# A change to a kernel

A Trainium2 kernel in raw Bass. Each change is traced through the code before it is run; then its result is given, and at the end why.

## The inputs

The reference program's inputs, by name, type and shape:

~~~text
x: float32 [50000, 128]
src: int32 [12500]
dst: int32 [12500]
edge_type_16: int32 [12500]
edge_weight: float32 [12500]
L0_gnn_pool_w: float32 [128, 128]
L0_gnn_pool_b: float32 [128]
L0_gnn_ln_pool_g: float32 [128]
L0_gnn_ln_pool_b: float32 [128]
L0_gnn_final_w: float32 [256, 128]
L0_gnn_final_b: float32 [128]
L0_gnn_ln_final_g: float32 [128]
L0_gnn_ln_final_b: float32 [128]
L0_gnn_coeff_raw: float32 []
L1_gnn_weight: float32 [9, 128, 128]
L1_gnn_comp: float32 [16, 8]
L1_gnn_bias: float32 [128]
~~~

## The kernel

This version passes the check below. Parts that the changes do not touch are left out, as marked.

~~~python
from contextlib import ExitStack
from functools import partial
import concourse.bass as bass
from concourse import mybir
P = 128
CH = 4
SRC = CH
NB = 8
REL = 16
PARTS = 3
LN_EPS = 1e-5
SKIP = 1 << 20
SLOTS = 4
TYPE_TILES = 8
LINE_BLOCKS = 4
GATHER_SLOTS = 4
OUT_LAG = 5
UNIT = 4
LEAD = 5
PAIR = 2
LATE = 8
COEF_SLOTS = 3
MASK_TILES = 14
APART_TILES = 7
APART = -3.0e38
ALU = mybir.AluOpType
ACT = mybir.ActivationFunctionType
# ... lines 28 to 32 left out
AX_X = mybir.AxisListType.X
def need(eng, sem, count):
    if isinstance(count, int) and count <= 0:
        return
    eng.wait_ge(sem, count)
class Chain:
    def __init__(self, eng, sem):
        self.eng, self.sem, self.count = eng, sem, 0
    def mark(self, ins):
        ins.then_inc(self.sem, 1)
        self.count += 1
        return self.count
    def need(self, at):
        self.eng.wait_ge(self.sem, at)
    def link(self, ins):
        self.need(self.mark(ins))
def gnn_kernel(nc, x, src_cols, dst_cols, dst_next_cols, dst_rows, dst_prev_rows, type_line,
               weight_cols, pool_w, pool_b, ln_pool_g, ln_pool_b, final_w, final_b, ln_final_g, ln_final_b,
               coeff_raw, weight, comp, bias, out):
    N, D = x.shape
    TILES = src_cols.shape[1]
    EP = TILES * P
    ROWS = CH * P
    DENSE = -(-N // ROWS)
    TAIL = (N - (DENSE - 1) * ROWS) // CH
    EDGE = -(-TILES // CH)
    GROUPS = DENSE + EDGE
    LAST_TILES = TILES - (EDGE - 1) * CH
    PAIRS = TILES // PAIR
    BLOCKS = -(-TILES // TYPE_TILES)
    LINES = -(-BLOCKS // LINE_BLOCKS)
    LINE_STEP = EDGE // 6
    TYPE_STEP = GROUPS - 13
    EDGE_ORDER = DENSE + 6
    DEGREES = TYPE_STEP - 5
    assert TILES % MASK_TILES == 0
    assert DENSE == TILES and D == P and (N - (DENSE - 1) * ROWS) % CH == 0 and TILES % PAIR == 0
    LAST_A = GROUPS + 6
    UNITS = -(-TILES // UNIT)
    LAST_C = UNITS + 2
    x1_table = nc.dram_tensor("x1_table", [N + EP, D], F32).ap()
    mask_line = nc.dram_tensor("mask_line", [1, TILES * P], U8).ap()
    apart_line = nc.dram_tensor("apart_line", [1, TILES * P], BF16).ap()
    x_dst_table = nc.dram_tensor("x_dst_table", [P, TILES * D], F32).ap()
    coef_line = nc.dram_tensor("coef_line", [TILES, NB, P], F32).ap()
    with ExitStack() as ctx:
        def sb(name, shape, dt=F32):
            return ctx.enter_context(nc.sbuf_tensor(name, shape, dt))
        def sem(name):
            return ctx.enter_context(nc.semaphore(name))
# ... lines 83 to 85 left out
        w_cen = sb("w_cen", [P, 12, D])
# ... lines 87 to 90 left out
        pool_bias3 = sb("pool_bias3", [PARTS, D], BF16)
        edge_beta = sb("edge_beta", [P, 1])
        ones3 = sb("ones3", [PARTS, P], BF16)
# ... lines 94 to 121 left out
        x_dst = sb("x_dst", [P, SLOTS, D])
        xT = sb("xT", [P, 2, CH + 1, D])
        pooled = sb("pooled", [P, 2, D])
        work = sb("work", [P, 8 * CH, D])
        agg_now = sb("agg_now", [P, 2, CH, D])
        outb = sb("outb", [P, 2, CH, D])
        junk = sb("junk", [P, 2 * CH + 1, D], BF16)
        bn = sb("bn", [P, CH, 6])
        st = sb("st", [P, 8, 3 * CH + 1])
        power = sb("power", [P, 2, 2, 3 * CH + 1])
        agg_all = sb("agg_all", [P, EDGE * CH, D])
        y_root = sb("y_root", [P, EDGE * CH * D])
        w_raw = y_root[:, 0:12 * D].rearrange("p (w d) -> p w d", w=12)
        zero = pooled[:, 0, :]
        x1 = work[:, 0:2 * CH, :].rearrange("p (b c) d -> p b c d", b=2)
        x1T = work[:, 2 * CH:4 * CH, :].rearrange("p (b c) d -> p b c d", b=2)
# ... lines 138 to 141 left out
        line_rows = outb[0:TYPE_TILES * NB, :, :, :].rearrange("p b c d -> p b (c d)")
        def bias_rows(k, n):
            return y_root[0:PARTS, (12 + 2 * k) * D:(12 + 2 * k + n) * D].rearrange("p (v d) -> p v d", v=n)
        def bias_halves(k, n):
            return y_root[0:PARTS, (20 + k) * D:(20 + k) * D + n * D // 2].bitcast(BF16).rearrange("p (v d) -> p v d", v=n)
        gathered = rows[:, :, :, :].rearrange("p s c d -> p (s c) d")
        out_tiles = work[:, 2 * UNIT:2 * UNIT + SLOTS * UNIT, :]
        seg = agg_now[0:TILES, :, :, :].rearrange("p b c d -> p (b c) d")
        prod = agg_all[:, 0:2 * NB * UNIT, :].rearrange("p (b m t) d -> p b m t d", b=2, m=NB)
        sums = agg_now[:, :, 0:UNIT, :]
        y_rows = work[:, 0:2 * UNIT, :].rearrange("p (b t) d -> p b t d", b=2)
        ps = ctx.enter_context(nc.psum_tensor("ps", [P, 8, 512], F32))
        def banks(a, n):
            return ps[:, a:a + n, :].rearrange("p b n -> p (b n)")
        XT, H = banks(0, 2), [banks(2, 1), banks(3, 1)]
        VT, HE, PT = banks(4, 1), ps[:, 5, 0:D], ps[:, 5, D:2 * D]
        Y = [banks(6, 1), banks(7, 1)]
        HALF = NB // 2
        DT = banks(1, 1)
        GT, GX, MT, ST = banks(4, 1), [banks(k, 1) for k in (4, 5, 0, 1)], [banks(2, 1), banks(3, 1)], [banks(6, 1), banks(7, 1)]
        TY = banks(5, 1)
        names = ("first_in", "pool_in", "rest_in", "coeff_in", "e_weight_in", "vectors_in", "bases_in", "rows_of_dst_in", "index_in", "edges_in", "mask_made", "mask_stored",
                 "types_in", "comp_in", "types_cast", "types_t", "onehot_made", "onehot_pe", "onehot_copied", "line_pe", "line_made", "const_ready", "ident_ready", "scat_ready",
                 "setup_dve", "bases_dve", "base_sums", "bases_ready", "soft_dve", "soft_act", "pe_a", "act_a", "pe_b", "pe_e", "act_h", "dve_q", "act_q",
                 "dve_t", "dve_te", "pool_b", "apart_stored", "agg_ready", "act_e", "scaled", "e_ready", "dve_v", "dve_x", "act_x", "dve_o", "pe_c", "pe_cp", "act_c", "dve_scan", "pe_d",
                 "act_y", "act_o", "dve_own", "deg_dve", "deg_pe", "root_centred", "col_sums", "root_ready", "c_own", "pe_g", "act_g",
                 "dve_prod", "pe_m", "dve_y", "dve_sum", "pe_s", "dve_r", "act_r", "act_out")
        S = {n: sem(n) for n in names}
        def sems(name, n):
            return [sem(f"{name}{j}") for j in range(n)]
        rows_in, dst_in, src_in = sems("rows_in", SLOTS), sems("dst_in", SLOTS), sems("src_in", SLOTS)
        dst_stored = sems("dst_stored", SLOTS)
        x1_stored, x1_scattered, out_stored = sems("x1_stored", 2), sems("x1_scattered", LEAD), sems("out_stored", 2)
        x1_in, out_scattered = sems("x1_in", GATHER_SLOTS), sems("out_scattered", SLOTS)
        line_stored, coefs_in = sems("line_stored", LINES), sems("coefs_in", COEF_SLOTS)
        masks_in, apart_in = sems("masks_in", TILES // MASK_TILES), sems("apart_in", 2)
        full = (DENSE - 1) * ROWS
        x_groups, x1_groups, out_groups = (
            t[0:full, :].rearrange("(g p c) d -> g p (c d)", p=P, c=CH) for t in (x, x1_table, out))
        x_tail, x1_tail, out_tail = (t[full:N, :].rearrange("(p c) d -> p (c d)", c=CH) for t in (x, x1_table, out))
        W_TOP, W_POOL, W_BOT, W_ROOT, W_BASE = 0, 1, 2, 3, 4
        GAM_F, BET_F, GAM_P, BET_P = 3, 4, 5, 6
        N_CONST = 10
        X1_ACT = CH - 1
        def tiles_in(q):
            return min(UNIT, TILES - q * UNIT)
        def products_upto(q, h, j):
            pairs = tiles_in(q) // PAIR
            return q * (UNIT // PAIR) * 2 + h * pairs + j + 1
        def line_of(c, k):
            r, rest = divmod(c - TYPE_STEP - 2 - k, LINE_STEP)
            return r if rest == 0 and 0 <= r < LINES else None
        def blocks_of(r):
            return range(r * LINE_BLOCKS, min((r + 1) * LINE_BLOCKS, BLOCKS))
        def tiles_of(block):
            return min(TYPE_TILES, TILES - block * TYPE_TILES)
        RES, TOP, ROOT, EDG = 0, CH, 2 * CH, 3 * CH
        def cols(a, b):
            return slice(a * D, b * D)
        def is_group(c, k):
            return 0 <= c - k < GROUPS
        def is_dense(c, k):
            return 0 <= c - k < DENSE
        def is_tile(c, k):
            return 0 <= c - LATE - k < TILES
        def since(c, first, every):
            assert (c - first) % every == 0
            return (c - first) // every
        def x1_tile(g, m):
            return x1[:, g % 2, m, :] if g < DENSE else agg_all[:, (g - DENSE) * CH + m, :]
        block = ctx.enter_context(nc.Block(no_gpsimd_drain=True))
        @block.sync
        def _(sp):
            def load(c):
                g, slot = c, c % SLOTS
                flat = rows[:, slot, 0:CH, :].rearrange("p c d -> p (c d)")
                if c == DENSE - 1:
                    into, of = flat[0:TAIL], x_tail
                elif c < DENSE:
                    into, of = flat, x_groups[g]
                elif c == GROUPS - 1:
                    into, of = flat[:, 0:LAST_TILES * D], x_dst_table[:, (g - DENSE) * CH * D:TILES * D]
                else:
                    into, of = flat, x_dst_table[:, bass.ds((g - DENSE) * CH * D, CH * D)]
                sp.dma_start(into, of).then_inc(rows_in[slot], 16)
# ... lines 227 to 234 left out
            load(3)
            sp.dma_start(w_raw[:, W_POOL, :], pool_w).then_inc(S["pool_in"], 16)
            def apart_load(k):
                need(sp, S["dve_scan"], (k - 1) * APART_TILES)
                part = slice(k * APART_TILES * P, (k + 1) * APART_TILES * P)
                sp.dma_start(apart[:, k % 2, :], apart_line[:, part].broadcast_to([P, APART_TILES * P])) \
                    .then_inc(apart_in[k % 2], 16)
            def since_apart(c):
                k, rest = divmod(c - LATE - 6, APART_TILES)
                return k + 1 if rest == 0 and 0 <= k and (k + 1) * APART_TILES < TILES else None
            def coef_load(q):
                r = q * PAIR // (TYPE_TILES * LINE_BLOCKS)
                sp.wait_ge(line_stored[r], 16 * len(blocks_of(r)))
                used = q - COEF_SLOTS
                if used >= 0:
                    sp.wait_ge(S["dve_prod"], products_upto(used * PAIR // UNIT, 1, used % (UNIT // PAIR)))
                sp.dma_start(coefs[:, q % COEF_SLOTS, :, :, :].rearrange("p t b e -> p (t b e)"),
                             coef_line[q * PAIR:(q + 1) * PAIR].rearrange("(o t) b e -> o (t b e)", o=1)
                             .broadcast_to([P, PAIR * NB * P])).then_inc(coefs_in[q % COEF_SLOTS], 16)
# ... lines 254 to 322 left out
        def _(pool):
# ... lines 324 to 326 left out
            pool.memset(one[:, :], 1.0).then_inc(S["const_ready"], 1)
            pool.memset(ones3[:, :], 1.0).then_inc(S["const_ready"], 1)
            pool.memset(ones_sq[:, :], 1.0).then_inc(S["const_ready"], 1)
            pool.iota(part_id[:, :], [[0, 1]], base=0, channel_multiplier=1,
                      allow_small_or_imprecise_dtypes=True).then_inc(S["const_ready"], 1)
            pool.memset(agg_all[:, TILES:EDGE * CH, :], 0.0).then_inc(S["const_ready"], 1)
            pool.memset(carry[:, :, :], 0.0).then_inc(S["const_ready"], 1)
            pool.iota(spare_rows[:, :], [[P, TILES]], base=N, channel_multiplier=1).then_inc(S["const_ready"], 1)
            pool.memset(comp_blocks[:, :], 0.0).then_inc(S["const_ready"], 1)
            pool.iota(rel_row[:, :], [[1, REL]], base=0, channel_multiplier=0,
                      allow_small_or_imprecise_dtypes=True).then_inc(S["const_ready"], 1)
            pool.wait_ge(S["const_ready"], N_CONST)
            pool.affine_select(out=ident[:, :], in_=zero[:, :], compare_op=ALU.not_equal, fill=1.0, base=0,
# ... lines 340 to 342 left out
            def indirect(*args):
                return pool.indirect_dma_start(*args, bounds_check=last_node, oob_is_err=False)
            def by(columns, t):
                return bass.IndirectOffsetOnAxis(ap=columns[:, t:t + 1].bitcast(U32), axis=0)
            def gather(rows_of, table, columns, t):
                return pool.indirect_dma_start(rows_of, None, table, by(columns, t))
            def gather_src(t):
                slot = t % SLOTS
                gather(rows[:, slot, SRC, :], x[:, :], src_i, t).then_inc(src_in[slot], 16)
            def gather_dst(t):
                slot = t % SLOTS
                indirect(x_dst[:, slot, :], None, x[:, :], by(dst_i, t)).then_inc(dst_in[slot], 16)
            def scale_src(t):
                slot = t % SLOTS
                pool.wait_ge(src_in[slot], 16 * (t // SLOTS + 1))
                r = rows[:, slot, SRC, :]
                pool.tensor_tensor(r, r, e_scale[:, t:t + 1].broadcast_to([P, D]), ALU.mult).then_inc(S["scaled"], 1)
            def step(s):
# ... lines 361 to 380 left out
                if is_group(s, 4) and not is_dense(s, 4):
                    d = s - 4 - DENSE
                    n = LAST_TILES if s - 4 == GROUPS - 1 else CH
                    if d == 0:
                        pool.wait_ge(S["scat_ready"], 1)
                        for j in range(2):
                            pool.wait_ge(x1_stored[j], 16 * (DENSE // 2))
                    pool.wait_ge(S["act_x"], s - 3)
                    pool.wait_ge(S["dve_x"], s - 3)
                    for m in range(n):
                        pool.indirect_dma_start(x1_table[:, :], by(scat_x, d * CH + m), x1_tile(s - 4, m), None) \
                            .then_inc(x1_scattered[d % LEAD], 16)
            for s in range(LAST_A + 1):
                step(s)
            for j in range(LEAD):
                tiles = sum(min(CH, TILES - d * CH) for d in range(j, EDGE, LEAD))
                pool.wait_ge(x1_scattered[j], 16 * tiles)
            for j in range(2):
                pool.wait_ge(out_stored[j], 16 * (DENSE // 2))
            def gather_x1(q):
                slot = q % GATHER_SLOTS
                for n in range(tiles_in(q)):
                    gather(gathered[:, slot * UNIT + n, :], x1_table[0:N, :], src_i, q * UNIT + n) \
                        .then_inc(x1_in[slot], 16)
            for q in range(GATHER_SLOTS - 1):
                gather_x1(q)
            def step_c(s):
                ahead, done = s + GATHER_SLOTS - 1, s - OUT_LAG
                if ahead < UNITS:
                    need(pool, S["pe_g"], s)
                    gather_x1(ahead)
                if 0 <= done < UNITS:
                    pool.wait_ge(S["act_out"], done + 1)
                    for n in range(tiles_in(done)):
                        indirect(out[:, :], by(scat_i, done * UNIT + n), out_tiles[:, done % SLOTS * UNIT + n, :], None) \
                            .then_inc(out_scattered[done % SLOTS], 16)
# ... lines 417 to 421 left out
        def _(pe):
            pe.wait_ge(S["ident_ready"], 1)
            pe.wait_ge(S["const_ready"], N_CONST)
            def step(s):
# ... lines 426 to 429 left out
                def turned():
                    if is_group(c, 5):
                        pe.wait_ge(S["act_x"], s - 4)
                        pe.wait_ge(S["dve_x"], s - 4)
                        need(pe, S["act_c"], s - 5)
                        for m in range(CH):
                            last = pe.transpose(VT[:, cols(m, m + 1)], x1_tile(c - 5, m), ident[:, :])
                        last.then_inc(S["pe_c"], 1)
                def root_bias():
                    if is_group(c, 6):
                        if is_dense(c, 8):
                            pe.wait_ge(S["dve_o"], s - 7)
                        elif c >= 8:
                            pe.wait_ge(S["act_o"], s - 7 - DENSE)
                        pe.matmul(Y[b], ones3[:, :], root_bias3[:, :], start=True, stop=False, skip_group_check=True)
                def rooted():
                    if is_group(c, 6):
                        pe.wait_ge(S["act_c"], s - 5)
                        for m in range(CH):
                            last = pe.matmul(Y[b][:, cols(m, m + 1)], x1T[:, b, m, :], w_cen[:, W_ROOT, :],
                                             start=False, stop=True, skip_group_check=True)
                        last.then_inc(S["pe_d"], 1)
                def rows_turned():
                    if is_group(c, 0):
                        need(pe, S["act_a"], s)
                        pe.wait_ge(rows_in[slot], 16 * since(c + SLOTS, slot, SLOTS))
                        if is_tile(c, 0):
                            pe.wait_ge(S["scaled"], s + 1 - LATE)
                        for m in range(CH + 1 if is_tile(c, 0) else CH):
                            last = pe.transpose(XT[:, cols(m, m + 1)], rows[:, slot, m, :], ident[:, :])
                        last.then_inc(S["pe_a"], 1)
                def first_bias():
                    if c == 1:
                        pe.wait_ge(S["setup_dve"], 1)
                    if is_group(c, 1):
                        d = c - 1 - DENSE - LEAD
                        if d >= 0:
                            pe.wait_ge(x1_scattered[d % LEAD], 16 * CH * (d // LEAD + 1))
                        need(pe, S["dve_t"], s - 2)
                        if is_group(c, 3) and not is_dense(c, 3):
                            pe.wait_ge(S["dve_v"], s - 2)
                        pe.matmul(H[1 - b], ones3[:, :], bias3[:, :], start=True, stop=False, skip_group_check=True)
                def first_layer():
                    if is_group(c, 1):
                        pe.wait_ge(S["act_a"], s)
                        if not is_dense(c, 1):
                            pe.wait_ge(S["agg_ready"], c - DENSE)
                        for m in range(CH):
                            last = pe.matmul(H[1 - b][:, cols(m, m + 1)], xT[:, 1 - b, m, :], w_cen[:, W_TOP, :],
                                             start=False, stop=is_dense(c, 1), skip_group_check=True)
                            if not is_dense(c, 1):
                                last = pe.matmul(H[1 - b][:, cols(m, m + 1)], agg_all[:, (c - 1 - DENSE) * CH + m, :],
                                                 w_cen[:, W_BOT, :], start=False, stop=True, skip_group_check=True)
                        last.then_inc(S["pe_b"], 1)
                def pooled_turned():
                    if is_tile(c, 4):
                        pe.wait_ge(S["dve_scan"], s - LATE - 3)
                    if is_tile(c, 2):
                        pe.wait_ge(S["dve_te"], s - LATE - 1)
                    if is_tile(c, 3):
                        pe.wait_ge(S["dve_te"], s - LATE - 2)
                        pe.transpose(PT, pooled[:, 1 - b, :], ident[:, :]).then_inc(S["pe_cp"], 1)
                def pooled_layer():
                    if is_tile(c, 2):
                        pe.wait_ge(S["dve_te"], s - LATE - 1)
                    if is_tile(c, 4):
                        pe.wait_ge(S["dve_scan"], s - LATE - 3)
                    if is_tile(c, 1):
                        if c == LATE + 1:
                            pe.wait_ge(S["setup_dve"], 3)
                        pe.matmul(HE, ones3[:, :], pool_bias3[:, :], start=True, stop=False, skip_group_check=True)
                        pe.matmul(HE, xT[:, 1 - b, SRC, :], w_cen[:, W_POOL, :],
                                  start=False, stop=True, skip_group_check=True).then_inc(S["pe_e"], 1)
                if c < EDGE_ORDER:
                    turned()
                    root_bias()
                    rooted()
                    first_bias()
                    first_layer()
                    rows_turned()
                    pooled_turned()
                    pooled_layer()
                else:
                    rows_turned()
                    first_bias()
                    first_layer()
                    turned()
                    pooled_turned()
                    pooled_layer()
                    root_bias()
                    rooted()
                if c == TYPE_STEP:
                    pe.wait_ge(S["types_cast"], 1)
                    pe.wait_ge(S["dve_scan"], TILES)
                    pe.transpose(TY[:, 0:TILES], types_f[:, :], ident[0:TILES, 0:TILES]).then_inc(S["types_t"], 1)
                r = line_of(c, 0)
# ... lines 526 to 534 left out
                if r is not None:
# ... lines 536 to 539 left out
                    pe.matmul(TY[0:k * NB, 0:n * P], comp_blocks[0:k * REL, 0:k * NB], onehot_t[0:k * REL, 0:n * P],
                              start=True, stop=True).then_inc(S["line_pe"], 1)
                if c in beside:
                    beside[c]()
            def ends():
                pe.wait_ge(S["deg_dve"], 1)
                pe.matmul(DT[0:1, 0:TILES], seg[:, 1, P - 1:P], ident[0:TILES, 0:TILES], start=True, stop=True)
                pe.matmul(DT[0:1, P:P + TILES], seg[:, 2, P - 1:P], ident[0:TILES, 0:TILES], start=True, stop=True) \
                    .then_inc(S["deg_pe"], 1)
            def carries():
                pe.wait_ge(S["deg_dve"], 2)
                pe.matmul(DT[0:TILES, 0:1], carry[0:1, 2, 0:TILES], one[0:1, 0:1], start=True, stop=True) \
                    .then_inc(S["deg_pe"], 1)
            def to_columns():
                pe.wait_ge(S["deg_dve"], 3)
                pe.transpose(DT[:, 0:TILES], seg[:, 4, :], ident[0:TILES, 0:TILES]).then_inc(S["deg_pe"], 1)
            def root_column_sums():
                pe.wait_ge(S["root_centred"], 1)
                pe.matmul(GT[:, 0:D], ones_sq[:, :], w_cen[:, W_ROOT, :], start=True, stop=True) \
                    .then_inc(S["col_sums"], 1)
            def base_column_sums(h):
                pe.wait_ge(S["bases_dve"], (h + 1) * NB // 4)
                pe.wait_ge(S["deg_dve"], 4)
                need(pe, S["bases_ready"], h)
                half = w_cen[:, W_BASE + h * NB // 2:W_BASE + (h + 1) * NB // 2, :].rearrange("p m d -> p (m d)")
                pe.matmul(DT, ones_sq[:, :], half, start=True, stop=True).then_inc(S["base_sums"], 1)
            beside = {DEGREES + 10: partial(base_column_sums, 0), DEGREES + 12: partial(base_column_sums, 1),
                      3: root_column_sums, DEGREES + 1: ends, DEGREES + 3: carries, DEGREES + 5: to_columns}
# ... lines 568 to 570 left out
            pe.wait_ge(S["deg_dve"], 4)
            pe.wait_ge(S["dve_o"], DENSE)
            pe.wait_ge(S["dve_scan"], TILES)
            pe.wait_ge(S["dve_t"], GROUPS)
            pe.wait_ge(S["line_made"], LINES)
            pe.wait_ge(S["act_a"], GROUPS)
            pe.wait_ge(S["bases_ready"], 2)
            def turned_rows(q):
                slot = q % GATHER_SLOTS
                bank = GX[q % len(GX)]
                if q >= len(GX):
                    pe.wait_ge(S["dve_prod"], products_upto(q - len(GX), 1, UNIT // PAIR - 1))
                pe.wait_ge(x1_in[slot], 16 * UNIT * (q // GATHER_SLOTS) + 16 * tiles_in(q))
                for n in range(tiles_in(q)):
                    last = pe.transpose(bank[:, cols(n, n + 1)], gathered[:, slot * UNIT + n, :], ident[:, :])
                last.then_inc(S["pe_g"], 1)
# ... lines 587 to 611 left out
        def _(act):
            vectors = (final_b, bias, pool_b, ln_final_g, ln_final_b, ln_pool_g, ln_pool_b)
            def vector_in(v, landed):
                act.dma_start(vec_raw[:, v, :], vectors[v].broadcast_to([P, D])).then_inc(landed, 16)
# ... lines 616 to 624 left out
            def softplus():
                act.wait_ge(S["soft_dve"], 1)
                nc.scalar.activation(soft[:, 2:3], soft[:, 1:2], ACT.Exp, scale=-1.0).then_inc(S["soft_act"], 1)
                act.wait_ge(S["soft_act"], 1)
                nc.scalar.activation(soft[:, 3:4], soft[:, 2:3], ACT.Ln, bias=1.0).then_inc(S["soft_act"], 1)
                nc.scalar.activation(soft[:, 6:7], soft[:, 2:3], ACT.Sqrt)
            def later_loads():
                act.dma_start(dst_n[:, :], dst_next_cols).then_inc(S["edges_in"], 16)
            def step(s):
                c = s
                b = c % 2
                def squared(bank, kind):
                    for m in range(CH):
                        last = nc.scalar.activation(junk[:, kind * CH + m, :], bank[:, cols(m, m + 1)], ACT.Square,
                                                    accum_out=power[:, b, 1, TOP + kind * CH + m:TOP + kind * CH + m + 1])
                    return last
                def turned():
                    if is_group(c, 5):
                        act.wait_ge(S["pe_c"], s - 4)
                        need(act, S["pe_d"], s - 6)
                        nc.scalar.copy(x1T[:, 1 - b, :, :].rearrange("p c d -> p (c d)"), VT).then_inc(S["act_c"], 1)
                def roots():
                    if 2 <= c <= GROUPS + 3:
                        act.wait_ge(S["dve_q"], s - 1)
                        if is_group(c, 5):
                            act.wait_ge(S["act_x"], s - 4)
                        nc.scalar.activation(st[:, 7, :], st[:, 6, :], ACT.Sqrt, scale=float(D)).then_inc(S["act_q"], 1)
                def rooted():
                    if is_dense(c, 6):
                        act.wait_ge(S["pe_d"], s - 5)
                        squared(Y[b], 1).then_inc(S["act_y"], 1)
                    elif is_group(c, 6):
                        act.wait_ge(S["pe_d"], s - 5)
                        if c - 6 - DENSE == EDGE - 4:
                            act.wait_ge(S["onehot_pe"], LINES)
                        nc.scalar.copy(y_root[:, bass.ds((s - 6 - DENSE) * CH * D, CH * D)], Y[b]) \
                            .then_inc(S["act_o"], 1)
                def first_layer():
                    if is_group(c, 4):
                        act.wait_ge(S["act_q"], s - 1)
                        if is_dense(c, 4):
                            need(act, S["pe_c"], s - 5)
                        else:
                            act.wait_ge(S["pe_b"], s - 3)
                        if is_dense(c, 4) and is_dense(c, 6):
                            act.wait_ge(x1_stored[b], 16 * since(c, 4 + b, 2))
                        for m in range(X1_ACT):
                            last = nc.scalar.activation(x1_tile(c - 4, m), hn[:, (c - 4) % SLOTS, m, :], ACT.Copy,
                                                        scale=st[:, 7, RES + m:RES + m + 1])
                        last.then_inc(S["act_x"], 1)
                def squares():
                    if is_group(c, 1):
                        act.wait_ge(S["pe_b"], s)
                        squared(H[1 - b], 0).then_inc(S["act_h"], 1)
                def pooled_squares():
                    if is_tile(c, 1):
                        act.wait_ge(S["pe_e"], s - LATE)
                        nc.scalar.activation(junk[:, 2 * CH, :], HE, ACT.Square, accum_out=power[:, b, 1, EDG:EDG + 1]) \
                            .then_inc(S["act_e"], 1)
                def rows_turned():
                    if is_group(c, 0):
                        act.wait_ge(S["pe_a"], s + 1)
                        need(act, S["pe_b"], s - 1)
                        if is_tile(c, 2):
                            act.wait_ge(S["pe_e"], s - LATE - 1)
                        n = CH + 1 if is_tile(c, 0) else CH
                        nc.scalar.copy(xT[:, b, 0:n, :].rearrange("p c d -> p (c d)"), XT[:, cols(0, n)]) \
                            .then_inc(S["act_a"], 1)
                def aggregates():
                    if is_group(c, 0) and not is_dense(c, 0):
                        d = c - DENSE
                        upto = min((d + 1) * CH, TILES)
                        act.wait_ge(S["dve_scan"], min(upto + 1, TILES))
                        if d == 0:
                            act.wait_ge(S["vectors_in"], 16 * 4)
                        line = agg_line[:, d * CH * P:upto * P]
                        nc.scalar.activation(line, line, ACT.Relu, bias=edge_beta[:, 0:1]).then_inc(S["agg_ready"], 1)
# ... lines 702 to 719 left out
                if r is not None:
                    act.wait_ge(S["line_pe"], r + 1)
                    if r == 0:
                        for j in range(2):
                            act.wait_ge(out_stored[j], 16 * (DENSE // 2))
                    if r >= 2:
                        act.wait_ge(line_stored[r - 2], 16 * len(blocks_of(r - 2)))
# ... lines 727 to 734 left out
            def step_c(s):
                c = s
                if 0 <= c - 3 < UNITS:
                    q = c - 3
                    act.wait_ge(S["dve_r"], q + 1)
                    need(act, S["act_out"], q)
                    nc.scalar.activation(st[:, 7, 0:UNIT], st[:, 6, 0:UNIT], ACT.Sqrt, scale=float(D)).then_inc(S["act_r"], 1)
                    act.wait_ge(S["act_r"], q + 1)
                    if q >= SLOTS:
# ... lines 744 to 751 left out
        def _(dve):
# ... lines 753 to 756 left out
            def centre(to, of, mean):
                n = to.shape[1]
                own.link(dve.tensor_reduce(mean, of, AX_X, ALU.add))
                own.link(dve.tensor_scalar(mean, mean, 1.0 / D, None, ALU.mult))
                own.mark(dve.tensor_tensor(to, of, mean.unsqueeze(2).broadcast_to([P, n, D]), ALU.subtract))
# ... lines 762 to 764 left out
            def split_bias(n):
                whole, less, last = (bias_rows(k, n) for k in range(3))
                high, mid = (bias_halves(k, n) for k in range(2))
                own.link(dve.tensor_copy(high, whole))
                own.link(dve.scalar_tensor_tensor(less, high, part_mask[0:PARTS, 0, 1:2], whole, ALU.mult, ALU.add))
                own.link(dve.tensor_copy(mid, less))
                own.link(dve.scalar_tensor_tensor(last, mid, part_mask[0:PARTS, 0, 2:3], less, ALU.mult, ALU.add))
                return last
# ... lines 773 to 781 left out
            def edge_scale():
                dve.wait_ge(S["soft_act"], 2)
                dve.wait_ge(S["e_weight_in"], 16)
                own.link(dve.tensor_scalar(soft[:, 5:6], soft[:, 0:1], 0.0, soft[:, 3:4], ALU.max, ALU.add))
                dve.tensor_scalar(e_scale[:, :], e_weight[:, :], soft[:, 5:6], 1.0, ALU.mult, ALU.add) \
                    .then_inc(S["e_ready"], 1)
            def mask():
                dve.wait_ge(S["rows_of_dst_in"], 16 * 2)
                dve.tensor_tensor(same_rows[:, :], d_cur[:, :], d_prev[:, :], ALU.is_equal).then_inc(S["mask_made"], 1)
                dve.wait_ge(S["mask_made"], 1)
                dve.tensor_scalar(apart_rows[:, :], same_rows[:, :], -1.0, -APART, ALU.add, ALU.mult) \
                    .then_inc(S["mask_made"], 1)
            def pool_bias():
                centre(vec_cen[:, 2:3, :], vec_raw[:, 2:3, :], row_mean[:, 14:15])
                own.need(own.count)
                own.link(dve.tensor_copy(bias_rows(0, 1)[:, 0, :], vec_cen[0:PARTS, 2, :]))
            def pool_bias_split():
                dve.tensor_copy(pool_bias3[:, :], split_bias(1)[:, 0, :]).then_inc(S["setup_dve"], 1)
            def pool_weights():
                dve.wait_ge(S["pool_in"], 16 * 2)
                own.link(dve.tensor_reduce(row_mean[:, 1:2], w_raw[:, 1:2, :], AX_X, ALU.add))
                own.link(dve.tensor_scalar(row_mean[:, 1:2], row_mean[:, 1:2], 1.0 / D, None, ALU.mult))
                dve.tensor_tensor(w_cen[:, 1:2, :], w_raw[:, 1:2, :], row_mean[:, 1:2].unsqueeze(2).broadcast_to([P, 1, D]),
                                  ALU.subtract).then_inc(S["setup_dve"], 1)
            same, pos, run, deg = (seg[:, k, :] for k in (0, 1, 2, 3))
            def runs_in_rows():
                own.link(dve.tensor_tensor(same, d_cur[:, :], d_prev[:, :], ALU.is_equal))
                own.mark(dve.tensor_tensor_scan(run, same, same, 1.0, ALU.mult, ALU.min))
                own.link(dve.tensor_copy(deg, same))
                own.link(dve.memset(deg[:, 0:1], 0.0))
                dve.tensor_tensor_scan(pos, deg, deg, 0.0, ALU.mult, ALU.add).then_inc(S["deg_dve"], 1)
            def bottom_and_root():
                dve.wait_ge(S["rest_in"], 16 * 3)
                dve.wait_ge(S["ident_ready"], 1)
                own.link(dve.tensor_tensor(w_raw[:, W_ROOT, :], w_raw[:, W_ROOT, :], ident[:, :], ALU.add))
                centre(vec_cen[:, 1:2, :], vec_raw[:, 1:2, :], row_mean[:, 13:14])
                own.link(dve.tensor_reduce(row_mean[:, W_BOT:W_ROOT + 1], w_raw[:, W_BOT:W_ROOT + 1, :], AX_X, ALU.add))
                own.link(dve.tensor_scalar(row_mean[:, W_BOT:W_ROOT + 1], row_mean[:, W_BOT:W_ROOT + 1], 1.0 / D, None,
                                           ALU.mult))
                dve.tensor_tensor(w_cen[:, W_BOT:W_ROOT + 1, :], w_raw[:, W_BOT:W_ROOT + 1, :],
                                  row_mean[:, W_BOT:W_ROOT + 1].unsqueeze(2).broadcast_to([P, 2, D]),
                                  ALU.subtract).then_inc(S["root_centred"], 1)
            def root_bias():
                own.need(own.count)
                own.link(dve.tensor_copy(bias_rows(0, 1)[:, 0, :], vec_cen[0:PARTS, 1, :]))
                dve.tensor_copy(root_bias3[:, :].rearrange("p (c d) -> p c d", c=CH),
                                split_bias(1).broadcast_to([PARTS, CH, D])).then_inc(S["root_ready"], 1)
            def root_without_mean():
                dve.wait_ge(S["col_sums"], 1)
                root = w_cen[:, W_ROOT, :]
                dve.scalar_tensor_tensor(root, GT[:, 0:D], -1.0 / D, root, ALU.mult, ALU.add).then_inc(S["root_ready"], 1)
            def tile_ends():
                dve.wait_ge(S["deg_pe"], 1)
                own.mark(dve.tensor_scalar(carry[:, 0, 0:TILES], DT[0:1, 0:TILES], 1.0, None, ALU.add))
                own.link(dve.tensor_copy(carry[:, 1, 0:TILES], DT[0:1, P:P + TILES]))
                dve.tensor_tensor_scan(carry[:, 2, 1:TILES], carry[:, 1, 0:TILES - 1], carry[:, 0, 0:TILES - 1], 0.0,
                                       ALU.mult, ALU.add).then_inc(S["deg_dve"], 1)
            def inverse_degrees():
                dve.wait_ge(S["deg_pe"], 2)
                own.link(dve.tensor_copy(carry_col[:, :], DT[0:TILES, 0:1]))
                own.link(dve.scalar_tensor_tensor(pos, run, carry_col[:, 0:1], pos, ALU.mult, ALU.add))
                own.link(dve.tensor_scalar(deg, pos, 1.0, None, ALU.add))
                dve.reciprocal(seg[:, 4, :], deg).then_inc(S["deg_dve"], 1)
            def degree_columns():
                dve.wait_ge(S["deg_pe"], 3)
                dve.tensor_copy(inv_deg[:, :], DT[:, 0:TILES]).then_inc(S["deg_dve"], 1)
            def scatter_rows():
                dve.wait_ge(S["index_in"], 16 * 2)
                dve.wait_ge(S["edges_in"], 16)
                own.link(dve.tensor_tensor(same_next[:, :], dst_i[:, :], dst_n[:, :], ALU.is_equal))
                own.link(dve.scalar_tensor_tensor(scat_i[:, :], same_next[:, :], float(SKIP), dst_i[:, :],
                                                  ALU.mult, ALU.add))
                dve.tensor_tensor(scat_x[:, :], scat_i[:, :], spare_rows[:, :], ALU.min) \
                    .then_inc(S["scat_ready"], 1)
            def bases(a, b):
                dve.wait_ge(S["bases_in"], 16)
                some = w_cen[:, W_BASE + a:W_BASE + b, :]
                mean = row_mean[:, 4 + a:4 + b]
                own.link(dve.tensor_reduce(mean, some, AX_X, ALU.add))
                own.link(dve.tensor_scalar(mean, mean, 1.0 / D, None, ALU.mult))
                dve.tensor_tensor(some, some, mean.unsqueeze(2).broadcast_to([P, b - a, D]), ALU.subtract) \
                    .then_inc(S["bases_dve"], 1)
            def bases_without_mean(h):
                dve.wait_ge(S["base_sums"], h + 1)
                half = w_cen[:, W_BASE + h * NB // 2:W_BASE + (h + 1) * NB // 2, :].rearrange("p m d -> p (m d)")
                dve.scalar_tensor_tensor(half, DT, -1.0 / D, half, ALU.mult, ALU.add).then_inc(S["bases_ready"], 1)
            def edge_columns():
                pool_weights()
                scatter_rows()
            def root_and_scale():
                root_without_mean()
                edge_scale()
            def types_to_float():
                dve.wait_ge(S["types_in"], 16)
                dve.tensor_copy(types_f[:, :], types_i[:, :]).then_inc(S["types_cast"], 1)
            def one_hot():
                dve.wait_ge(S["types_t"], 1)
                dve.tensor_tensor(onehot.rearrange("p (t r) -> p t r", r=REL),
                                  TY[:, 0:TILES].unsqueeze(2).broadcast_to([P, TILES, REL]),
                                  rel_row[:, :].unsqueeze(1).broadcast_to([P, TILES, REL]), ALU.is_equal) \
                    .then_inc(S["onehot_made"], 1)
            def one_hot_rows(r):
                if r == 0:
                    for j in range(SLOTS):
                        dve.wait_ge(dst_stored[j], 16 * len(range(j, TILES, SLOTS)))
                dve.wait_ge(S["onehot_pe"], r + 1)
                need(dve, S["line_pe"], r)
                n = len(blocks_of(r)) * P
                k = tiles_of(blocks_of(r)[-1]) * REL
                dve.tensor_copy(onehot_t[0:k, 0:n], TY[0:k, 0:n]).then_inc(S["onehot_copied"], 1)
            def early():
                mask()
                bottom_and_root()
            def hot_and_degrees():
                one_hot()
                degree_columns()
# ... lines 898 to 904 left out
            def moments(a, b, par):
                at = own.mark(dve.tensor_tensor(st[:, 0, a:b], bn[:, a:b, 1], bn[:, a:b, 4], ALU.subtract))
                own.mark(dve.tensor_tensor(power[:, par, 1, a:b], bn[:, a:b, 2], bn[:, a:b, 5], ALU.add))
                return at
            def spread(a, b):
                return own.mark(dve.scalar_tensor_tensor(st[:, 2, a:b], st[:, 0, a:b], 0.25 * D, st[:, 0, a:b],
                                                         ALU.mult, ALU.mult))
            def variance(a, b, par):
                return own.mark(dve.scalar_tensor_tensor(st[:, 5, a:b], power[:, par, 1, a:b], D * LN_EPS, st[:, 2, a:b],
                                                         ALU.add, ALU.add))
            def step(s):
# ... lines 916 to 920 left out
                def stats_of(m):
                    if fresh:
                        own.mark(dve.bn_stats(bn[:, RES + m, :], hn[:, (c - 3) % SLOTS, m, :]))
                if stats:
                    own.need(own.count)
                    first = moments(RES, TOP, 1 - b)
                    read_at = own.count
                def residual():
                    if fresh:
                        if is_dense(c, 3):
                            dve.wait_ge(S["pool_b"], s - 2)
                        h = hn[:, (c - 3) % SLOTS, :, :].rearrange("p c d -> p (c d)")
                        dve.scalar_tensor_tensor(h, h if is_dense(c, 3) else H[1 - b], 0.0,
                                                 rows[:, (c - 3) % SLOTS, 0:CH, :].rearrange("p c d -> p (c d)"),
                                                 ALU.max, ALU.add).then_inc(S["dve_v"], 1)
                residual()
                if stats:
                    own.need(first)
                    spread_at = spread(RES, TOP)
                def variances():
                    if not stats:
                        return
                    if is_group(c, 2):
                        dve.wait_ge(S["act_h"], s - 1)
                    if is_dense(c, 7):
                        dve.wait_ge(S["act_y"], s - 6)
                    if is_tile(c, 2):
                        dve.wait_ge(S["act_e"], s - LATE - 1)
                    own.need(spread_at)
                    return variance(RES, EDG + 1, 1 - b)
                def inverses(at):
                    if stats:
                        own.need(at)
                        dve.reciprocal(st[:, 6, :], st[:, 5, :]).then_inc(S["dve_q"], 1)
                def scanned():
                    if is_tile(c, 4):
                        t = c - LATE - 4
                        if t % APART_TILES == 0:
                            dve.wait_ge(apart_in[t // APART_TILES % 2], 16 * (t // APART_TILES // 2 + 1))
                        dve.wait_ge(S["pe_cp"], t + 1)
                        need(dve, S["dve_scan"], t)
                        before = 0.0 if t == 0 else agg_line[:, bass.ds(t * P - 1, 1)]
                        dve.tensor_tensor_scan(agg_line[:, bass.ds(t * P, P)],
                                               apart[:, t // APART_TILES % 2, bass.ds(t % APART_TILES * P, P)],
                                               PT, before, ALU.add, ALU.max).then_inc(S["dve_scan"], 1)
                def roots_ready():
                    if stats:
                        dve.wait_ge(S["act_q"], s - 1)
                def pooled_scaled():
                    if is_tile(c, 2):
                        need(dve, S["pe_cp"], s - LATE - 3)
                        dve.scalar_tensor_tensor(pooled[:, b, :], HE, st[:, 7, EDG:EDG + 1],
                                                 vec_raw[:, GAM_P, :], ALU.mult, ALU.mult).then_inc(S["dve_te"], 1)
                def scaled():
                    if is_group(c, 2):
                        for m in range(CH):
                            h = H[b][:, cols(m, m + 1)]
                            last = dve.scalar_tensor_tensor(hn[:, (c - 2) % SLOTS, m, :] if is_dense(c, 2) else h, h,
                                                            st[:, 7, TOP + m:TOP + m + 1], vec_raw[:, GAM_F, :],
                                                            ALU.mult, ALU.mult)
                            if m < CH - 1:
                                own.mark(last)
                        last.then_inc(S["dve_t"], 1)
                def dense_out():
                    if is_dense(c, 7):
                        if c >= 9:
                            dve.wait_ge(out_stored[b], 16 * since(c, 8 - b, 2))
                        dve.tensor_tensor(outb[:, b, :, :], Y[1 - b].rearrange("p (c d) -> p c d", c=CH),
                                          st[:, 7, ROOT:ROOT + CH].unsqueeze(2).broadcast_to([P, CH, D]), ALU.mult) \
                            .then_inc(S["dve_o"], 1)
                def edge_beta_added():
                    if is_group(c, 2) and not is_dense(c, 2):
                        h = H[b].rearrange("p (c d) -> p c d", c=CH)
                        dve.wait_ge(S["dve_t"], s - 1)
                        own.mark(dve.tensor_tensor(
                            h, h, vec_raw[:, BET_F:BET_F + 1, :].broadcast_to([P, CH, D]), ALU.add))
                def first_layer():
                    if is_group(c, 4):
                        if is_dense(c, 4):
                            need(dve, S["pe_c"], s - 5)
                        else:
                            dve.wait_ge(S["pe_b"], s - 3)
                        if is_dense(c, 4) and is_dense(c, 6):
                            dve.wait_ge(x1_stored[b], 16 * since(c, 4 + b, 2))
                        for m in range(X1_ACT, CH):
                            last = dve.tensor_scalar(x1_tile(c - 4, m), hn[:, (c - 4) % SLOTS, m, :],
                                                     st[:, 7, RES + m:RES + m + 1], None, ALU.mult)
                            if m < CH - 1:
                                own.mark(last)
                        last.then_inc(S["dve_x"], 1)
                def residual_ready():
                    if fresh:
                        own.need(read_at)
                        dve.wait_ge(S["dve_v"], s - 2)
                if c < EDGE_ORDER:
                    at = variances()
                    residual_ready()
                    stats_of(0)
                    inverses(at)
                    scanned()
                    stats_of(1)
                    roots_ready()
                    scaled()
                    first_layer()
                    stats_of(2)
                    pooled_scaled()
                    stats_of(3)
                    dense_out()
                    edge_beta_added()
                else:
                    residual_ready()
                    stats_of(0)
                    at = variances()
                    stats_of(1)
                    inverses(at)
                    stats_of(2)
                    stats_of(3)
                    scanned()
                    roots_ready()
                    pooled_scaled()
                    scaled()
                    first_layer()
# ... lines 1043 to 1054 left out
            def step_c(s):
# ... lines 1056 to 1100 left out
                if last_unit:
                    own.need(at)
                    need(dve, S["act_r"], q)
                    dve.reciprocal(st[:, 6, 0:n_q], st[:, 5, 0:n_q]).then_inc(S["dve_r"], 1)
                for j in range(1, UNIT // PAIR):
                    product(1, j)
# ... lines 1107 to 1119 left out
def kernel(x, src, dst, edge_type_16, edge_weight, L0_gnn_pool_w, L0_gnn_pool_b, L0_gnn_ln_pool_g,
# ... lines 1121 to 1126 left out
    N, E = x.shape[0], src.shape[0]
    tiles = -(-E // P)
    def line(a, fill, extra=0):
        return np.concatenate([a, np.full(tiles * P + extra - E, fill, a.dtype)])
    def by_tile(a):
        return np.ascontiguousarray(a.reshape(tiles, P).T)
# ... lines 1133 to 1149 left out
    for name, a in arrays.items():
# ... lines 1151 to 1153 left out
        aps[name] = nc.dram_tensor(f"in_{name}", a.shape, mybir.dt.from_np(a.dtype), kind="ExternalInput").ap()
    aps["out"] = nc.dram_tensor("out_rows", x.shape, F32, kind="ExternalOutput").ap()
# ... lines 1156 to 1159 left out
~~~

## The check

Each version is built for the chip and then run in the instruction-level simulator with its race detector on. The run must end, and the outputs must be finite and agree with the reference within bounds. A version can fail by a data race, a semaphore race, a deadlock, NaN or inf, wrong values, a read of memory that it has not written, or a refusal by the build. The simulator fills memory that was never written with NaN and refuses most reads of bytes that still belong to an earlier tile.

## Change 1, to the kernel above

~~~diff
--- before.py
+++ after.py
@@ -154,7 +154,7 @@
         def banks(a, n):
             return ps[:, a:a + n, :].rearrange("p b n -> p (b n)")
         XT, H = banks(0, 2), [banks(2, 1), banks(3, 1)]
-        VT, HE, PT = banks(4, 1), ps[:, 5, 0:D], ps[:, 5, D:2 * D]
+        VT, HE, PT = banks(4, 1), [ps[:, 5, 0:D], ps[:, 5, 2 * D:3 * D]], ps[:, 5, D:2 * D]
         Y = [banks(6, 1), banks(7, 1)]
         HALF = NB // 2
         DT = banks(1, 1)
@@ -462,9 +462,6 @@
                     if c == 1:
                         pe.wait_ge(S["setup_dve"], 1)
                     if is_group(c, 1):
-                        d = c - 1 - DENSE - LEAD
-                        if d >= 0:
-                            pe.wait_ge(x1_scattered[d % LEAD], 16 * CH * (d // LEAD + 1))
                         need(pe, S["dve_t"], s - 2)
                         if is_group(c, 3) and not is_dense(c, 3):
                             pe.wait_ge(S["dve_v"], s - 2)
@@ -484,27 +481,23 @@
                 def pooled_turned():
                     if is_tile(c, 4):
                         pe.wait_ge(S["dve_scan"], s - LATE - 3)
-                    if is_tile(c, 2):
-                        pe.wait_ge(S["dve_te"], s - LATE - 1)
                     if is_tile(c, 3):
                         pe.wait_ge(S["dve_te"], s - LATE - 2)
                         pe.transpose(PT, pooled[:, 1 - b, :], ident[:, :]).then_inc(S["pe_cp"], 1)
                 def pooled_layer():
-                    if is_tile(c, 2):
-                        pe.wait_ge(S["dve_te"], s - LATE - 1)
-                    if is_tile(c, 4):
-                        pe.wait_ge(S["dve_scan"], s - LATE - 3)
+                    if is_tile(c, 3):
+                        pe.wait_ge(S["dve_te"], s - LATE - 2)
                     if is_tile(c, 1):
                         if c == LATE + 1:
                             pe.wait_ge(S["setup_dve"], 3)
-                        pe.matmul(HE, ones3[:, :], pool_bias3[:, :], start=True, stop=False, skip_group_check=True)
-                        pe.matmul(HE, xT[:, 1 - b, SRC, :], w_cen[:, W_POOL, :],
+                        pe.matmul(HE[1 - b], ones3[:, :], pool_bias3[:, :], start=True, stop=False, skip_group_check=True)
+                        pe.matmul(HE[1 - b], xT[:, 1 - b, SRC, :], w_cen[:, W_POOL, :],
                                   start=False, stop=True, skip_group_check=True).then_inc(S["pe_e"], 1)
                 if c < EDGE_ORDER:
                     turned()
                     root_bias()
+                    first_bias()
                     rooted()
-                    first_bias()
                     first_layer()
                     rows_turned()
                     pooled_turned()
@@ -679,7 +672,7 @@
                 def pooled_squares():
                     if is_tile(c, 1):
                         act.wait_ge(S["pe_e"], s - LATE)
-                        nc.scalar.activation(junk[:, 2 * CH, :], HE, ACT.Square, accum_out=power[:, b, 1, EDG:EDG + 1]) \
+                        nc.scalar.activation(junk[:, 2 * CH, :], HE[1 - b], ACT.Square, accum_out=power[:, b, 1, EDG:EDG + 1]) \
                             .then_inc(S["act_e"], 1)
                 def rows_turned():
                     if is_group(c, 0):
@@ -933,10 +926,10 @@
                         dve.scalar_tensor_tensor(h, h if is_dense(c, 3) else H[1 - b], 0.0,
                                                  rows[:, (c - 3) % SLOTS, 0:CH, :].rearrange("p c d -> p (c d)"),
                                                  ALU.max, ALU.add).then_inc(S["dve_v"], 1)
-                residual()
                 if stats:
                     own.need(first)
                     spread_at = spread(RES, TOP)
+                residual()
                 def variances():
                     if not stats:
                         return
@@ -969,7 +962,7 @@
                 def pooled_scaled():
                     if is_tile(c, 2):
                         need(dve, S["pe_cp"], s - LATE - 3)
-                        dve.scalar_tensor_tensor(pooled[:, b, :], HE, st[:, 7, EDG:EDG + 1],
+                        dve.scalar_tensor_tensor(pooled[:, b, :], HE[b], st[:, 7, EDG:EDG + 1],
                                                  vec_raw[:, GAM_P, :], ALU.mult, ALU.mult).then_inc(S["dve_te"], 1)
                 def scaled():
                     if is_group(c, 2):
~~~

### Trace

1. The hunks in order.
 (a) `HE` becomes a list of two regions of `ps[:, 5]`, columns 0:D and 2D:3D; `PT` stays at D:2D.
 (b) `first_bias` on PE loses its wait on `x1_scattered`.
 (c) `pooled_turned` loses `dve_te >= s-LATE-1`. `pooled_layer` loses that wait and its `dve_scan` wait, and gains `dve_te >= s-LATE-2`. Its matmuls write `HE[1 - b]`.
 (d) For `c < EDGE_ORDER`, `first_bias()` moves before `rooted()`.
 (e) ACT's `pooled_squares` reads `HE[1 - b]`.
 (f) DVE's `residual()` moves after `spread`.
 (g) DVE's `pooled_scaled` reads `HE[b]`.

2. Names and slots in (a), (e), (g). LATE = 8, so tile t has its PE matmul and ACT square at step t+9 and its DVE scaling at step t+10. Tile 0: step 9 has b = 1, so PE writes HE[0] and ACT reads HE[0]; at step 10 b = 0 and DVE reads HE[0]. Tile 1: step 10 writes HE[1], step 11 (b = 1) reads HE[1]. The parities agree. With D = 128 the second region is columns 256:384 of a 512-column fp32 bank, in bounds and clear of PT at 128:256. Operand types are unchanged.

3. Does `start=True` on one HE half harm the other half or PT? It clears written-bits over the whole bank, not data. The two HE matmuls of a tile stand next to each other on PE, and MATMULs run in program order, so the second accumulates on bits that the first has just set. Nothing else in bank 5 accumulates at that time. Closed by the adjacency of the two `pe.matmul(HE[1 - b], ...)` lines.

4. Byte reuse of HE. At step c, PE writes tile c-9 over tile c-11. `pe.wait_ge(S["dve_te"], s - LATE - 2)` is dve_te >= c-10, so tiles 0..c-11 are scaled. That scaling followed `act_e` through `variances` and the roots, so ACT's read of tile c-11 is done as well. At c = 11 the value is 1: tile 0 is scaled before tile 2 overwrites HE[0]. No byte is overwritten early.

5. PT reuse. The transpose at step c handles tile c-11. The retained `dve_scan >= s - LATE - 3` is c-11, so tile c-12 has been scanned. The wait also precedes `pooled_layer` on the same queue, so losing the second `dve_scan` wait changes nothing. `pooled[:, b, :]` is still guarded by `pe_cp >= s-LATE-3`. PT's bytes are safe.

6. The bank. All three regions lie in bank 5 across all 128 partitions. The Trainium skill's PSUM page says that two engines on one bank and quadrant at once raise an error, disjoint columns included. Is PE's write in step c ordered with DVE's read of HE[b] in step c (tile c-10)? The old wait, dve_te >= c-9, meant that tile c-10 was scaled before either PE write. The new one, dve_te >= c-10, covers only tile c-11.

7. Test it at c = 10, where `c < EDGE_ORDER` holds because TILES is a multiple of 14 and DENSE equals TILES. On PE, `is_tile(10, 3)` and `is_tile(10, 4)` are false, so neither pooled function waits. The printed waits of the step before the HE[1] write are:
 - act_x and dve_x >= 6, act_c >= 5, dve_o >= 3;
 - dve_t >= 8, which DVE meets in its step 9 (`scaled` of group 7);
 - act_a >= 10, rows_in, and scaled >= 3.
 None follows DVE's step 10 `pooled_scaled`, which reads HE[0] and raises dve_te to 1.

8. Could DVE's read instead be held behind PE's write? `pooled_scaled` at step 10 comes after `variances` (act_h >= 9, act_e >= 1) and `roots_ready` (act_q >= 9). ACT's call order is left out. It can be bounded: before the change, the step 10 HE matmul waited for dve_te >= 1, raised by that same `pooled_scaled`. Anything that DVE instruction waits for therefore cannot depend on the matmul, or the passing version would deadlock. So ACT's `roots` of step 10 does not sit behind `pe_e >= 2`. The diff leaves that order alone. Nothing printed orders the two in either direction.

9. A middle trip, c = 20. PE waits dve_scan >= 9, which DVE's step 20 scan of tile 8 raises, and dve_te >= 10 (tile 9 scaled). PE then transposes tile 9 into PT and writes tile 11 to HE[1]. Meanwhile DVE goes from that scan through `roots_ready`, `scaled` and `first_layer` to `pooled_scaled`, which reads tile 10 from HE[0]. PE write and DVE read of bank 5 are unordered again. In the later order, `scanned`, `roots_ready`, `pooled_scaled` leaves them closer still. On the last transpose trip, c = TILES+10, `is_tile(c, 2)` is false and no HE read remains; the earlier trips suffice.

10. ACT's square of tile c-10 in step c-1 also reads bank 5. PE's step c has only act_a >= c from that ACT step, and the place of `pooled_squares` relative to `rows_turned` is left out. This second exposure stays undecided.

11. The removed `x1_scattered` wait. Each edge group's `x1_tile` is its own range of `agg_all`, so a scatter's source is not rewritten by a later group. `prod` reuses `agg_all` in the final phase, after Pool's waits for the complete total on each `x1_scattered[j]` and then gathers, `x1_in` and `pe_g`. A full total cannot be met by a subset. Pool's lines 361 to 380 are left out; the printed lines show no lost ordering.

12. `first_bias` before `rooted`. It waits for dve_t >= c-2, from DVE step c-1, which needs at most act_y from groups whose `pe_d` came in PE step c-2. For edge groups, dve_v >= c-2 comes from DVE's residual at the start of step c, after step c-1. Neither needs this step's `rooted`, and H and Y are different banks, so no cycle appears.

13. `residual` after `spread`. `own.need(first)` waits only for DVE's own `moments` mark. `spread` touches `st[:, 2]`, which residual does not use, and `spread_at` is still set before `variances`. This is only a delay.

14. Weighing. Buffer parity, byte reuse, reordering and the dropped scatter wait all close. What remains is bank 5: doubling HE inside one bank removes the byte hazard but not the bank hazard, and the wait that kept PE's HE and PT writes apart from DVE's HE read is gone from the first edge tiles onward. The forecast is a PSUM bank conflict between PE and DVE, reported as a data race. The remaining doubt is whether left-out lines on SP or Pool supply an indirect order.

Verdict before the run: it fails with a data race (chance of passing: 10 in 100).

### Result

The version failed with a data race.

~~~text
PsumBankConflict: PSUM bank conflict (core 0): DVE READ(ps) and the earlier PE WRITE(ps) both use PSUM bank 5, partitions 0-31, and nothing orders them: the earlier instruction is PE instruction #150 and engine DVE is only synchronized with PE instructions through #134.
Prior Instruction I-3315 :  PE Matmult out=[dt.float32@ps_set+2816:[[4096, 128], [1, 128]]] in=[dt.bfloat16@pool_bias3_set:[[128, 3], [1, 128]], dt.bfloat16@ones3_set:[[128, 3], [1, 128]]] start_tensor_calc=True stop_tensor_calc=False tile_size=(32, 128) tile_position=(0, 0) 
Current Instruction I-11856 : DVE TensorScalarPtr out=[dt.float32@pooled_set:[[256, 128], [1, 128]]] in=[dt.float32@ps_set+2560:[[4096, 128], [1, 128]], dt.float32@st_set+103:[[104, 128], [1, 1]], dt.float32@vec_raw_set+640:[[896, 128], [1, 128]]] op0=AluOpType.mult reverse0=False op1=AluOpType.mult reverse1=False apply_transpose=False is_tensor_scalar_addr=False is_scalar_tensor_tensor=True is_tensor_tensor_scan=False negate_second_output=False  update:S[dve_te]++1
~~~

## Why change 1 failed

Another version passed the same check. Against the failing version (the hunks that bear on the fault; 2 others are left out):

~~~diff
--- before.py
+++ after.py
@@ -154,7 +154,7 @@
         def banks(a, n):
             return ps[:, a:a + n, :].rearrange("p b n -> p (b n)")
         XT, H = banks(0, 2), [banks(2, 1), banks(3, 1)]
-        VT, HE, PT = banks(4, 1), [ps[:, 5, 0:D], ps[:, 5, 2 * D:3 * D]], ps[:, 5, D:2 * D]
+        VT, HE, PT = banks(4, 1), ps[:, 5, 0:D], ps[:, 5, D:2 * D]
         Y = [banks(6, 1), banks(7, 1)]
         HALF = NB // 2
         DT = banks(1, 1)
@@ -481,17 +481,21 @@
                 def pooled_turned():
                     if is_tile(c, 4):
                         pe.wait_ge(S["dve_scan"], s - LATE - 3)
+                    if is_tile(c, 2):
+                        pe.wait_ge(S["dve_te"], s - LATE - 1)
                     if is_tile(c, 3):
                         pe.wait_ge(S["dve_te"], s - LATE - 2)
                         pe.transpose(PT, pooled[:, 1 - b, :], ident[:, :]).then_inc(S["pe_cp"], 1)
                 def pooled_layer():
-                    if is_tile(c, 3):
-                        pe.wait_ge(S["dve_te"], s - LATE - 2)
+                    if is_tile(c, 2):
+                        pe.wait_ge(S["dve_te"], s - LATE - 1)
+                    if is_tile(c, 4):
+                        pe.wait_ge(S["dve_scan"], s - LATE - 3)
                     if is_tile(c, 1):
                         if c == LATE + 1:
                             pe.wait_ge(S["setup_dve"], 3)
-                        pe.matmul(HE[1 - b], ones3[:, :], pool_bias3[:, :], start=True, stop=False, skip_group_check=True)
-                        pe.matmul(HE[1 - b], xT[:, 1 - b, SRC, :], w_cen[:, W_POOL, :],
+                        pe.matmul(HE, ones3[:, :], pool_bias3[:, :], start=True, stop=False, skip_group_check=True)
+                        pe.matmul(HE, xT[:, 1 - b, SRC, :], w_cen[:, W_POOL, :],
                                   start=False, stop=True, skip_group_check=True).then_inc(S["pe_e"], 1)
                 if c < EDGE_ORDER:
                     turned()
@@ -962,7 +966,7 @@
                 def pooled_scaled():
                     if is_tile(c, 2):
                         need(dve, S["pe_cp"], s - LATE - 3)
-                        dve.scalar_tensor_tensor(pooled[:, b, :], HE[b], st[:, 7, EDG:EDG + 1],
+                        dve.scalar_tensor_tensor(pooled[:, b, :], HE, st[:, 7, EDG:EDG + 1],
                                                  vec_raw[:, GAM_P, :], ALU.mult, ALU.mult).then_inc(S["dve_te"], 1)
                 def scaled():
                     if is_group(c, 2):
~~~

`HE` became two column ranges of one bank: `ps[:, 5, 0:D]` and `ps[:, 5, 2 * D:3 * D]`. At the same time PE's wait `dve_te >= s - LATE - 1` was replaced by `s - LATE - 2`. That protects the bytes of one HE half but not the bank.

The message's PE write at `ps_set+2816` is 5·512 + 256, so `HE[1]`; its operands make it the bias matmul. The DVE read at `ps_set+2560` is `HE[0]`, written to slot 0 of `pooled`. Both fit an even step. Counting the printed PE calls (waits not counted) puts #150 at the bias matmul of step 10, so likely tile 1's write beside `pooled_scaled` of tile 0. In step 10 neither pooled wait applies, since `is_tile(10, 3)` and `is_tile(10, 4)` are false, and no other printed wait ties PE to that read.

The repair restores `is_tile(c, 2)` with `dve_te >= s - LATE - 1`: at step 10 PE needs `dve_te` 1, raised by that read. This orders the two and cures the fault. The return to one `HE` goes with it.

The deciding rule is the message's bank check, which the Trainium skill's PSUM page supports: two engines on one bank and quadrant collide even at disjoint columns, with an error and mostly wrong read data. A chip would be harmed whenever they overlap (not run).

The trace in hindsight. The forecast was right. Steps 6 to 8 decided it: bank 5, the old wait `c-9` against the new `c-10`, and no order in either direction at step 10. The recounted waits there hold (`act_x` 6, `dve_t` 8, `act_a` 10, `scaled` 3), and the addresses match step 7's pair. One statement is false, in step 10 of the trace: `act_a >= c` is not the only wait of PE's step c on ACT's step c-1, since `act_x >= s - 4` and `act_c >= s - 5` are raised in that ACT step too. The forecast does not rest on it, and the place of `pooled_squares` among those ACT calls is still left out.

Step 10, on ACT's square, rested on left-out lines and stays unnamed by the message; in the passing version `dve_te >= s - LATE - 1` covers it, since that DVE read follows `act_e`. Step 11 also leaned on left-out Pool lines. The positions of the printed hunks show that the passing version keeps the `x1_scattered` removal and the move of `first_bias`, so steps 11 and 12 are settled for the simulator only; two hunks are left out, so whether it keeps the move of `residual` (step 13) is not shown.

To carry over. When a PSUM buffer is doubled inside one bank and a wait is loosened to match, check order per bank and quadrant between engines, not per column range: the wait that byte reuse no longer needs may be what kept a TensorE write off a VectorE read.
